# A change to a kernel

A Trainium2 kernel in raw Bass. Each change is traced through the code before it is run; then its result is given, and at the end why.

## The inputs

From the reference program:

~~~python
kernel_name = 'mk_gps_d1_gnn_r16_cf8a9a'
~~~

The reference program's inputs, by name, type and shape:

~~~text
x: float32 [6250, 256]
src: int32 [100000]
dst: int32 [100000]
L0_gnn_W1: float32 [256, 256]
L0_gnn_b1: float32 [256]
L0_gnn_W2: float32 [256, 256]
L0_gnn_b2: float32 [256]
L0_mix_Wq: float32 [256, 256]
L0_mix_Wkv: float32 [512, 256]
L0_mix_Wproj: float32 [256, 256]
L0_mix_bproj: float32 [256]
L0_ffn_Wr: float32 [256, 8]
L0_ffn_br: float32 [8]
L0_ffn_ln_g: float32 [8, 256]
L0_ffn_ln_b: float32 [8, 256]
L0_ffn_W1: float32 [8, 256, 1024]
L0_ffn_b1: float32 [8, 1024]
L0_ffn_W2: float32 [8, 1024, 256]
L0_ffn_b2: float32 [8, 256]
~~~

## The kernel

This version passes the check below. Parts that the changes do not touch are left out, as marked.

~~~python
import concourse.bass as bass
from concourse import mybir
from contextlib import ExitStack
F32 = mybir.dt.float32
F32R = mybir.dt.float32r
I32 = mybir.dt.int32
BF16 = mybir.dt.bfloat16
ALU = mybir.AluOpType
ACT = mybir.ActivationFunctionType
AX = mybir.AxisListType
DVE_ENGINE = mybir.EngineType.DVE
P = 128
N, D, E = 6250, 256, 100000
NT = -(-N // P)
TAIL = N - (NT - 1) * P
ET = -(-E // P)
EPAD = ET * P - E
PAD_DST = 1 << 14
# ... lines 19 to 24 stand in the diff
SG = -(-STEPS // P)
OFFROW = 20
HEADS, HD = 8, 32
NX, HID = 8, 1024
KC = D // P
HC = HID // P
TS = 256
FT = (2 * N + NX * (TS - 1)) // TS
SC = FT * TS // P
# ... lines 34 to 39 left out
O_G = O_B1 + HC
O_B = O_G + KC
O_B2 = O_B + KC
SP_P, SP_W = 125, 800
assert SP_P * SP_W == E
XCH = 7
XIN = NT // XCH
# ... lines 47 to 52 left out
def gps_layer(nc, x, src, dst, wqkv, wproj, bproj, gw1, gb1, gw2, gb2, wr, br, wide, vectors, out):
    whole = ExitStack()
    sems = {}
    def sem(name):
        if name not in sems:
            sems[name] = nc.alloc_semaphore(name=name)
        return sems[name]
# ... lines 60 to 65 left out
    def dram(name, shape, dt):
        return nc.dram_tensor(name, shape, dt, kind="Internal").ap()
    def sb(ctx, name, shape, dt=F32):
        return ctx.enter_context(nc.sbuf_tensor(name, shape, dt))
# ... lines 70 to 73 left out
    def link(eng, s, ins):
        tallies[s] = tallies.get(s, 0) + 1
        ins.then_inc(sem(s), 1)
        eng.wait_ge(sem(s), tallies[s])
    e_dst = dram("edges_dst", [ET * P, 1], I32)
# ... lines 79 to 85 stand in the diff
    e_dst_rows = e_dst.rearrange("(t p) o -> t (p o)", p=P)
    e_src_rows = e_src.rearrange("(t p) o -> t (p o)", p=P)
    def by_turn(eng, body):
        body(0, 0, True)
        body(1, 1, True)
        with eng.Fori(1, NT // 2) as n:
            body(n * 2, 0, False)
            body(n * 2 + 1, 1, False)
        body(NT - 1, 0, False)
    with whole, nc.allow_non_contiguous_dma("a few columns of one word"):
        node = sb(whole, "node", [P, BLOCKS, D])
        ident = sb(whole, "ident", [P, P])
        ones = sb(whole, "ones", [P, P])
        dis = sb(whole, "dis", [P, BLOCKS])
        valid = sb(whole, "valid", [P, NT])
        w_qkv = sb(whole, "w_qkv", [P, KC, 3 * D])
        w_proj = sb(whole, "w_proj", [P, KC, D])
        w_g = [sb(whole, f"w_g{i}", [P, KC, D]) for i in range(2)]
        b_g = [sb(whole, f"b_g{i}", [P, D]) for i in range(2)]
        b_proj = sb(whole, "b_proj", [P, D])
        w_r = sb(whole, "w_r", [P, KC, NX])
# ... lines 107 to 117 stand in the diff
        srcs = sb(steps_ctx, "srcs", [P, SG * P], I32)
        offs = sb(steps_ctx, "offs", [1, NT * OFFROW], I32)
# ... lines 120 to 123 left out
        with ExitStack() as ph:
# ... lines 125 to 136 left out
            base = sb(ph, "base", [SP_P, 1])
# ... lines 138 to 143 left out
            with nc.Block() as block:
# ... lines 145 to 159 left out
                def _(pool):
                    pool.memset(ones[:, :], 1.0).then_inc(sem("consts"), 1)
# ... lines 162 to 168 left out
                    pool.affine_select(out=ident[:, :], in_=ident[:, :], compare_op=ALU.not_equal, fill=1.0, base=0,
                                       pattern=[[-1, P]], channel_multiplier=1).then_inc(sem("consts"), 1)
                    pool.affine_select(out=tri[:, :], in_=ones[:, :], compare_op=ALU.is_gt, fill=0.0, base=0,
                                       pattern=[[1, P]], channel_multiplier=-1).then_inc(sem("consts"), 1)
                    pool.affine_select(out=valid[:, :], in_=valid[:, :], compare_op=ALU.is_gt, fill=0.0, base=N,
                                       pattern=[[-P, NT]], channel_multiplier=-1).then_inc(sem("consts"), 1)
                    pool.affine_select(out=hmask[:, :, :], in_=hmask[:, :, :], compare_op=ALU.is_ge, fill=0.0, base=0,
                                       pattern=[[P, KC], [-HD, HEADS]], channel_multiplier=1).then_inc(sem("consts"), 1)
                    pool.wait_ge(sem("consts"), 10)
                    pool.affine_select(out=hmask[:, :, :], in_=hmask[:, :, :], compare_op=ALU.is_gt, fill=0.0, base=HD,
                                       pattern=[[-P, KC], [HD, HEADS]], channel_multiplier=-1).then_inc(sem("consts"), 1)
                @block.vector
                def _(v):
# ... lines 182 to 186 left out
                    v.memset(node[:, NT - 1:BLOCKS, :], 0.0).then_inc(sem("tail0"), 1)
# ... lines 188 to 196 left out
                def _(t):
                    t.wait_ge(sem("consts"), 11)
                    t.wait_ge(sem("viol"), 1)
                    t.matmul(ps[0][0:1, 0:1], viol[:, :], ones[0:SP_P, 0:1], start=True, stop=True).then_inc(sem("viol_sum"), 1)
            with nc.Block() as block:
# ... lines 202 to 206 left out
                def _(v):
                    unordered = v.value_load(flag[0:1, 0:1], min_val=0, max_val=1)
                    with v.If(unordered > 0):
# ... lines 210 to 214 left out
                        with v.Fori(0, NT) as b:
                            n = b * per + done
                            v.tensor_scalar(mask[:, :], b_f[:, 0:SP_W], bcur[:, :], None, ALU.is_equal).then_inc(sem("ord2"), 1)
                            v.wait_ge(sem("ord2"), n + 1)
                            v.tensor_tensor_scan(scan[:, :], onesr[:, :], mask[:, :], 0.0, ALU.mult, ALU.add).then_inc(sem("ord2"), 1)
# ... lines 220 to 222 left out
                            v.tensor_tensor(shift[:, :], ps[0][0:SP_P, 0:1], base[:, :], ALU.add).then_inc(sem("ord2"), 1)
                            v.wait_ge(sem("ord2"), n + 3)
                            v.scalar_tensor_tensor(scan[:, :], scan[:, :], shift[:, :], mask[:, :], ALU.add, ALU.mult).then_inc(sem("ord2"), 1)
                            v.wait_ge(sem("ord2"), n + 4)
                            v.tensor_tensor(rank[:, :], rank[:, :], scan[:, :], ALU.add).then_inc(sem("ord2"), 1)
                            v.tensor_tensor(base[:, :], base[:, :], ps[1][0:SP_P, 0:1], ALU.add).then_inc(sem("ord2"), 1)
# ... lines 229 to 232 left out
                def _(t):
                    unordered = t.value_load(flag[0:1, 0:1], min_val=0, max_val=1)
                    with t.If(unordered > 0):
                        with t.Fori(0, NT) as b:
                            t.wait_ge(sem("ord_tot"), b + 1)
                            t.matmul(ps[0][0:SP_P, 0:1], tri[0:SP_P, 0:SP_P], viol[:, :], start=True, stop=True)
                            t.matmul(ps[1][0:SP_P, 0:1], ones[0:SP_P, 0:SP_P], viol[:, :], start=True, stop=True).then_inc(sem("ord_sum"), 1)
# ... lines 240 to 257 left out
        with ExitStack() as ph:
# ... lines 259 to 277 left out
            dist2 = sb(ph, "dist2", [P, 2, P], BF16)
# ... lines 279 to 282 left out
            stat = sb(ph, "stat", [P, NT, 6])
            mv = sb(ph, "mv", [P, NT, 2])
# ... lines 285 to 307 left out
            with nc.Block() as block:
# ... lines 309 to 336 left out
                def _(pool):
# ... lines 338 to 346 left out
                    for g in range(SG):
                        pool.wait_ge(sem("t_i"), g + 1)
                        at = bass.IndirectOffsetOnAxis(ap=t_i[:, g:g + 1], axis=0)
                        pool.indirect_dma_start(rows_i[:, 0, g, :], None, e_dst_rows, at).then_inc(sem("rows_d"), 16)
                    for g in range(SG):
                        at = bass.IndirectOffsetOnAxis(ap=t_i[:, g:g + 1], axis=0)
# ... lines 353 to 355 left out
                    def one_hots(i, q, is_first):
                        if not (is_first and q == 0):
                            pool.wait_ge(sem("onehot_p"), i * PER_P)
                        pool.tensor_copy(d_col[:, :], dloc[:, bass.ds(i * SPI + OF_P[0][0], PER_P)]).then_inc(sem("d_col"), 1)
                        pool.wait_ge(sem("d_col"), i + 1)
                        for h, (lo, hi) in enumerate(OF_P):
                            if not is_first:
                                pool.wait_ge(sem("counted"), i * 2 + h - 3)
                            pool.nop(nofuse=True)
                            for k in range(lo, hi):
                                d = k - OF_P[0][0]
                                pool.tensor_scalar(onehot[:, q, k, :], iota_b[:, :], d_col[:, d:d + 1], None,
                                                   ALU.is_equal).then_inc(sem("onehot_p"), 1)
# ... lines 369 to 395 left out
                                v.bn_stats(stat[:, t, :], node[:, t, :]).then_inc(sem("stat"), 1)
# ... lines 397 to 402 left out
                    v.wait_ge(sem("stat"), NT)
                    for t in range(NT):
                        v.bn_aggr(mv[:, t, :], stat[:, t, :]).then_inc(sem("mv"), 1)
                    v.wait_ge(sem("mv"), NT)
                    v.tensor_scalar(rstd[:, :], mv[:, :, 1], LN_EPS, None, ALU.add).then_inc(sem("var"), 1)
# ... lines 408 to 412 left out
                    def one_hots(i, q, is_first):
                        for h, (lo, mid) in enumerate(OF_V):
                            if not is_first:
                                v.wait_ge(sem("counted"), i * 2 + h - 3)
                            v.tensor_tensor(onehot[:, q, lo:mid, :], iota_b[:, None, :].to_broadcast([P, mid - lo, P]),
                                            dloc[:, bass.ds(i * SPI + lo, mid - lo), None].to_broadcast([P, mid - lo, P]),
                                            ALU.is_equal).then_inc(sem("onehot_v"), 1)
                        if not (is_first and q == 0):
                            keep_counts(i - 1, 1 - q)
# ... lines 422 to 491 left out
                    a.wait_ge(sem("var"), 1)
# ... lines 493 to 495 left out
                    def one_hots(i, q, is_first):
                        if not (is_first and q == 0):
                            a.wait_ge(sem("onehot_a"), i * PER_A)
                        for h, k in enumerate(OF_A):
                            a.activation(dist2[:, h, :], iota_b[:, :], ACT.Square, scale=-1.0,
                                         bias=dloc[:, bass.ds(i * SPI + k, 1)]).then_inc(sem("dist2"), 1)
                        if is_first and q == 0:
                            a.wait_ge(sem("nmr"), 1)
                        row = node[:, bass.ds(i, 1), :].rearrange("p o d -> p (o d)")
                        a.activation(row, row, ACT.Identity, scale=rstd[:, bass.ds(i, 1)], bias=nmr[:, bass.ds(i, 1)]
                                     ).then_inc(sem("normed"), 1)
                        for h, k in enumerate(OF_A):
                            a.wait_ge(sem("dist2"), i * PER_A + h + 1)
                            if not is_first:
                                a.wait_ge(sem("counted"), i * 2 + h - 3)
                            a.activation(onehot[:, q, k, :], dist2[:, h, :], ACT.Relu, scale=-1.0, bias=ones[:, 0:1]
                                         ).then_inc(sem("onehot_a"), 1)
# ... lines 513 to 533 left out
        def stage_indices(a, layer, i, part, is_first=False):
# ... lines 535 to 568 left out
        def dense(ap):
            return ap.rearrange("p o d -> p (o d)")
        def tile(buf, t):
            return dense(buf[:, bass.ds(t, 1), :])
# ... lines 573 to 708 left out
        def conv_scalar(a, layer, more=None, lag=LAG):
            def scale(n, q):
# ... lines 711 to 714 left out
            def body(n, q, has):
                if has(-1):
                    scale(n + 1, 1 - q)
                if has(0):
                    a.wait_ge(sem(f"c_t{layer}"), n + 1)
                    later(a, f"c_m{layer}", n - 1, n, 2)
                    a.activation(aggt[q][:, :], ps_t[q][:, :], ACT.Copy).then_inc(sem(f"c_at{layer}"), 1)
                if has(2):
                    a.wait_ge(sem(f"c_z{layer}"), n - 1)
                    later(a, f"c_h{layer}", n - 3, n, 4)
                    a.activation(ez[q][:, :], zz[q][:, :], ACT.Exp).then_inc(sem(f"c_e{layer}"), 1)
# ... lines 726 to 729 left out
        def conv_tensor(t, layer, more=None, lag=LAG):
# ... lines 731 to 749 left out
        def conv_vector(v, layer, n, q, has):
            if has(1):
# ... lines 752 to 754 left out
                v.tensor_tensor(zz[1 - q][:, :].rearrange("p (h d) -> p h d", h=2),
                                ps_z[1 - q][:, :].rearrange("p (h d) -> p h d", h=2),
                                b_g[layer][:, None, :].to_broadcast([P, 2, D]), ALU.add).then_inc(sem(f"c_z{layer}"), 1)
            if has(2):
                v.wait_ge(sem(f"c_e{layer}"), n - 1)
                v.tensor_scalar(ez[q][:, :], ez[q][:, :], 1.0, -1.0, ALU.min, ALU.add).then_inc(sem(f"c_k{layer}"), 1)
                v.wait_ge(sem(f"c_k{layer}"), n - 1)
# ... lines 762 to 777 stand in the diff
                @block.sync
                def _(sp):
                    def body(n, q, has):
                        if has(2):
                            sp.wait_ge(sem("c_u0"), n - 1)
                            sp.dma_start(table[1][bass.ds((n - 2) * 2 * P, 2 * P), :].rearrange("(h p) d -> p h d", p=P),
                                         pair(accv, n - 2)).then_inc(sem("tab1"), 16)
# ... lines 785 to 803 left out
                def _(a):
                    a.wait_ge(sem("ctx_w"), 1)
                    a.activation(ctx_q[:, :, :].rearrange("p c o -> p (c o)"), ps_m[:, :], ACT.Copy).then_inc(sem("ctx_s"), 1)
# ... lines 807 to 810 left out
        with ExitStack() as ph:
# ... lines 812 to 827 left out
            with nc.Block() as block:
# ... lines 829 to 859 left out
                def _(a):
                    for part in range(len(QSTAGE)):
                        stage_indices(a, 1, 0, part, True)
                    def one(i, is_first, is_last=False):
                        if not is_first:
                            a.wait_ge(sem("a_t"), i)
                        a.activation(qc[:, :], tile(node, i), ACT.Copy).then_inc(sem("a_qc"), 1)
# ... lines 867 to 874 left out
                        a.activation(whi[:, :], wraw[:, :], ACT.Copy).then_inc(sem("w_hi"), 1)
# ... lines 876 to 881 left out
                        a.activation(mixb[:, :], ps_o[:, 0:D], ACT.Copy).then_inc(sem("a_mix"), 1)
# ... lines 883 to 890 left out
                def _(v):
                    def one(i, is_first, is_last):
# ... lines 893 to 899 left out
                        for k in range(SPI):
# ... lines 901 to 918 left out
                            if k == 15:
# ... lines 920 to 922 left out
                                v.tensor_tensor(tile(node, i), xb[:, :], b_proj[:, :], ALU.add).then_inc(sem("a_xadd"), 1)
                                v.wait_ge(sem("a_xadd"), i + 1)
                                v.wait_ge(sem("a_mix"), i + 1)
                                v.tensor_tensor(tile(node, i), tile(node, i), mixb[:, :], ALU.add).then_inc(sem("a_node"), 1)
# ... lines 927 to 964 left out
                    with t.Fori(1, NT) as i:
                        one(i, False)
# ... lines 967 to 988 stand in the diff
            lg = sb(ph, "lg", [P, NT, NX])
            tri = sb(ph, "trif", [P, P])
# ... lines 991 to 993 left out
            starts = sb(ph, "starts", [1, FT])
            ea, eb, ec = (sb(ph, f"route_{n}", [P, NT, NX]) for n in "abc")
            oh = [sb(ph, f"oh{i}", [P, NT, NX]) for i in range(2)]
            top = sb(ph, "top", [P, 2, NT])
            small = sb(ph, "small", [P, NT])
# ... lines 999 to 1007 left out
            ps_t, ps_z, ps_l, ps_a, ps_b = bk[0:2], bk[2:4], bk[4], bk[5], bk[6]
            ps_xt = (ps_a, ps_b)
            with nc.Block() as block:
                @block.sync
                def _(sp):
                    for c in range(XIN):
                        n = XCH - (c == XIN - 1)
                        sp.wait_ge(sem("c_u1"), -(-(c + 1) * XCH // 2))
                        sp.dma_start(sums[1 + c * XCH * P:1 + (c * XCH + n) * P, :].rearrange("(t p) d -> p t d", p=P),
                                     node[:, c * XCH:c * XCH + n, :]).then_inc(sem("f_sums"), 16)
                    sp.dma_start(sums[1 + (NT - 1) * P:1 + N, :], node[0:TAIL, NT - 1, :]).then_inc(sem("f_sums"), 16)
# ... lines 1019 to 1029 stand in the diff
                def _(pool):
                    pool.iota(rev[:, :], pattern=[[-1, NX]], base=NX, channel_multiplier=0,
                              allow_small_or_imprecise_dtypes=True).then_inc(sem("f_c"), 1)
                    pool.iota(starts[:, :], pattern=[[TS, FT]], base=0, channel_multiplier=0,
                              allow_small_or_imprecise_dtypes=True).then_inc(sem("f_c"), 1)
                    pool.memset(keep[:, :, :], 1.0).then_inc(sem("f_c"), 1)
                    pool.memset(one8[:, :], 1.0).then_inc(sem("f_c"), 1)
                    pool.iota(dumpp[:, :, :], pattern=[[P, 2], [0, NT]], base=DUMP, channel_multiplier=1,
# ... lines 1038 to 1044 stand in the diff
                    pool.iota(places[:, :], pattern=[[1, P]], base=0, channel_multiplier=0,
                              allow_small_or_imprecise_dtypes=True).then_inc(sem("f_tags"), 1)
                    pool.wait_ge(sem("f_c"), 6)
                    pool.affine_select(out=keep[:, :, :], in_=keep[:, :, :], compare_op=ALU.not_equal, fill=0.0, base=0,
                                       pattern=[[0, NX], [1, NT]], channel_multiplier=0).then_inc(sem("f_c"), 1)
                    pool.affine_select(out=dumpp[:, :, :], in_=dumpp[:, :, :], compare_op=ALU.is_ge, fill=0.0, base=-N,
                                       pattern=[[0, 2], [P, NT]], channel_multiplier=1).then_inc(sem("f_c"), 1)
                    def body(n, q, has):
                        if has(2):
# ... lines 1054 to 1056 left out
                            pool.tensor_tensor(xs[q][:, :, :], pair(node, n - 2),
                                               hh[q][:, :].rearrange("p (h d) -> p h d", h=2), ALU.add
                                               ).then_inc(sem("f_xs"), 1)
                            pool.wait_ge(sem("f_xs"), n - 1)
                            pool.nop(nofuse=True)
                            pool.tensor_tensor(pair(node, n - 2), pair(node, n - 2),
# ... lines 1063 to 1081 stand in the diff
                        if has(3):
                            a.wait_ge(sem("f_t"), n - 2)
                            later(a, "f_l", n - 4, n, 5)
                            a.activation(xst[1 - q][:, :], ps_xt[1 - q][:, :], ACT.Copy).then_inc(sem("f_at"), 1)
# ... lines 1086 to 1089 left out
                    a.activation(both[:, :], both[:, :], ACT.Sqrt).then_inc(sem("f_std"), 1)
                    a.wait_ge(sem("f_lmax"), 1)
# ... lines 1092 to 1115 stand in the diff
                        ins = t.matmul(ps_l[:, BLOCKS * NX:(BLOCKS + 1) * NX], ones[:, :], w_r[:, c, :],
                                       start=(c == 0), stop=(c == KC - 1))
                    ins.then_inc(sem("f_ws"), 1)
                    def router(n, q, has):
# ... lines 1120 to 1126 left out
                        if has(4):
                            t.wait_ge(sem("f_at"), n - 3)
                            for h in range(2):
                                for c in range(KC):
                                    j = h * KC + c
                                    ins = t.matmul(ps_l[:, bass.ds((n * 2 - 8 + h) * NX, NX)], xst[q][:, j * P:(j + 1) * P],
# ... lines 1133 to 1135 left out
                    t.wait_ge(sem("f_m"), 1)
                    t.wait_ge(sem("f_c"), 6)
# ... lines 1138 to 1153 stand in the diff
                        return ap[:, :, None].to_broadcast([P, NT, NX])
                    def b49(ap):
                        return ap[:, None, :].to_broadcast([P, NT, NX])
                    def body(n, q, has):
                        conv_vector(v, 1, n, q, has)
                        if has(3):
                            v.wait_ge(sem("f_xs"), n - 2)
                            for h in range(2):
                                v.bn_stats(dense(stat[:, bass.ds((n - 3) * 2 + h, 1), :]), xs[1 - q][:, h, :]
# ... lines 1163 to 1172 stand in the diff
                    link(v, "f_v", v.tensor_copy(w_sum[:, :], ps_l[:, BLOCKS * NX:(BLOCKS + 1) * NX]))
                    link(v, "f_v", v.tensor_tensor(eb[:, :, :], b8(mean), b49(w_sum[:, :]), ALU.mult))
                    link(v, "f_v", v.tensor_tensor(lg[:, :, :], ps_l[:, 0:NT * NX].rearrange("p (t e) -> p t e", e=NX),
                                                   eb[:, :, :], ALU.subtract))
                    v.wait_ge(sem("f_std"), 1)
                    link(v, "f_v", v.reciprocal(rstd[:, :], rstd[:, :]))
                    link(v, "f_v", v.tensor_tensor(both[:, :], rstd[:, :], rstd[:, :], ALU.mult))
                    link(v, "f_v", v.tensor_tensor(both[:, :], both[:, :], var, ALU.mult))
                    v.tensor_scalar(both[:, :], both[:, :], LN_EPS, None, ALU.add).then_inc(sem("f_var"), 1)
                    link(v, "f_v", v.tensor_tensor(lg[:, :, :], lg[:, :, :], b8(rstd[:, :]), ALU.mult))
                    link(v, "f_v", v.tensor_tensor(lg[:, :, :], lg[:, :, :], b49(b_r[:, :]), ALU.add))
                    link(v, "f_v", v.tensor_reduce(small[:, :], lg[:, :, :], AX.X, ALU.max))
                    v.tensor_tensor(ea[:, :, :], lg[:, :, :], b8(small[:, :]), ALU.subtract).then_inc(sem("f_lmax"), 1)
                    v.wait_ge(sem("f_std"), 2)
                    link(v, "f_v", v.reciprocal(both[:, :], both[:, :]))
                    link(v, "f_v", v.tensor_tensor(both[:, :], both[:, :], rstd[:, :], ALU.mult))
                    v.scalar_tensor_tensor(nmr[:, :], mean, -1.0, both[:, :], ALU.mult, ALU.mult).then_inc(sem("f_nmr"), 1)
                    v.wait_ge(sem("f_exp"), 1)
                    link(v, "f_v", v.tensor_reduce(small[:, :], ea[:, :, :], AX.X, ALU.add))
                    link(v, "f_v", v.reciprocal(small[:, :], small[:, :]))
                    link(v, "f_v", v.tensor_tensor(ea[:, :, :], ea[:, :, :], b8(small[:, :]), ALU.mult))
                    v.wait_ge(sem("f_c"), 8)
                    for j in range(2):
                        link(v, "f_v", v.tensor_reduce(top[:, j, :], ea[:, :, :], AX.X, ALU.max))
                        link(v, "f_v", v.tensor_tensor(eb[:, :, :], ea[:, :, :], b8(top[:, j, :]), ALU.is_equal))
                        link(v, "f_v", v.tensor_tensor(eb[:, :, :], eb[:, :, :], b49(rev[:, :]), ALU.mult))
                        link(v, "f_v", v.tensor_reduce(small[:, :], eb[:, :, :], AX.X, ALU.max))
                        link(v, "f_v", v.tensor_tensor(oh[j][:, :, :], eb[:, :, :], b8(small[:, :]), ALU.is_equal))
                        if j == 0:
                            link(v, "f_v", v.scalar_tensor_tensor(
                                ea[:, :, :].rearrange("p t e -> p (t e)"), oh[0][:, :, :].rearrange("p t e -> p (t e)"), -4.0,
# ... lines 1204 to 1212 stand in the diff
                    link(v, "f_v", v.tensor_copy(tot[:, :, :], ps_b[:, 0:NT * NX].rearrange("p (t e) -> p e t", e=NX)))
                    flat = "p e t -> p (e t)"
                    link(v, "f_v", v.tensor_tensor_scan(incl[:, :, :].rearrange(flat), keep[:, :, :].rearrange(flat),
                                                        tot[:, :, :].rearrange(flat), 0.0, ALU.mult, ALU.add))
                    link(v, "f_v", v.tensor_scalar(n_f[:, :], incl[:, :, NT - 1], float(TS - 1), None, ALU.add))
                    link(v, "f_v", v.tensor_copy(n_i[:, :], n_f[:, :]))
                    link(v, "f_v", v.tensor_scalar(n_i[:, :], n_i[:, :], -TS, None, ALU.bitwise_and))
                    link(v, "f_v", v.tensor_copy(n_f[:, :], n_i[:, :]))
                    link(v, "f_v", v.tensor_tensor_scan(st[:, :], one8[:, :], n_f[:, :], 0.0, ALU.mult, ALU.add))
                    link(v, "f_v", v.tensor_tensor(st[:, :], st[:, :], n_f[:, :], ALU.subtract))
                    link(v, "f_v", v.tensor_tensor(ge[:, :, :], st[0:1, None, :].to_broadcast([1, FT, NX]),
                                                   starts[:, :, None].to_broadcast([1, FT, NX]), ALU.is_le))
                    link(v, "f_v", v.tensor_reduce(which[:, :], ge[:, :, :], AX.X, ALU.add))
                    v.tensor_scalar(which_i[:, :], which[:, :], 1.0, float(-1), ALU.mult, ALU.add).then_inc(sem("f_which"), 1)
                    link(v, "f_v", v.tensor_tensor(incl[:, :, :], incl[:, :, :], tot[:, :, :], ALU.subtract))
                    link(v, "f_v", v.tensor_tensor(incl[:, :, :], incl[:, :, :], st[:, :, None].to_broadcast([P, NX, NT]), ALU.add))
                    link(v, "f_v", v.tensor_tensor(ea[:, :, :], ps_a[:, 0:NT * NX].rearrange("p (t e) -> p t e", e=NX),
                                                   incl[:, :, :].rearrange("p e t -> p t e"), ALU.add))
                    for j in range(2):
                        link(v, "f_v", v.tensor_tensor(eb[:, :, :], ea[:, :, :], oh[j][:, :, :], ALU.mult))
# ... lines 1233 to 1255 stand in the diff
                    link(v, "f_v", v.tensor_tensor(slot_sum[:, :], every, slot_no[:, :], ALU.add))
        acc_ctx.close()
        with ExitStack() as ph:
            ctx_name[0] = "ffn"
# ... lines 1260 to 1266 stand in the diff
            xh = sb(ph, "xh", [P, KC, TS], F32R)
            xl = sb(ph, "xl", [P, KC, TS], F32R)
            hr = sb(ph, "hr", [P, 4, TS])
            hh = [sb(ph, f"hhi{i}", [P, HC, TS], F32R) for i in range(2)]
            hl = [sb(ph, f"hlo{i}", [P, HC, TS], F32R) for i in range(2)]
            ys = [sb(ph, f"ys{i}", [P, 2, D]) for i in range(2)]
# ... lines 1273 to 1286 left out
            with nc.Block() as block:
# ... lines 1288 to 1321 left out
                def _(a):
                    def scaled(n, q, is_first):
# ... lines 1324 to 1327 left out
                        for c in range(KC):
                            a.activation(xe[:, c, :], ps_x[:, c * TS:(c + 1) * TS], ACT.Identity,
                                         scale=vec[q][:, O_G + c:O_G + c + 1], bias=vec[q][:, O_B + c:O_B + c + 1]
                                         ).then_inc(sem("e_xe"), 1)
                    def one(n, q, is_first, is_last):
                        for m in range(HC):
# ... lines 1334 to 1336 left out
                            a.activation(hr[:, m % 4, :], ps_h[m % 4][:, 0:TS], ACT.Gelu,
                                         bias=vec[q][:, O_B1 + m:O_B1 + m + 1]).then_inc(sem("e_g"), 1)
# ... lines 1339 to 1343 left out
                def _(v):
                    def split_x(n, q, is_first):
# ... lines 1346 to 1350 left out
                        v.tensor_tensor(xl[:, :, :], xe[:, :, :], xh[:, :, :].bitcast(F32), ALU.subtract).then_inc(sem("e_xs"), 1)
                    def one(n, q, is_first, is_last):
                        if not is_first:
                            v.wait_ge(sem("e_y"), n - 1)
                        for m in range(HC):
                            v.wait_ge(sem("e_g"), n * HC + m + 1)
                            v.tensor_copy(hh[q][:, m, :], hr[:, m % 4, :]).then_inc(sem("e_hs"), 1)
# ... lines 1358 to 1366 left out
                                v.wait_ge(sem(f"e_add{h}"), (n - 1) * 16)
                        v.tensor_tensor(ys[q][:, :, :], ps_y[:, :].rearrange("p (h d) -> p h d", h=2),
# ... lines 1369 to 1376 stand in the diff
                @block.gpsimd
                def _(pool):
                    def gather(n, q, is_first):
# ... lines 1380 to 1383 left out
                        pool.nop(nofuse=True)
                        for h in range(2):
# ... lines 1386 to 1392 stand in the diff
                            for h in range(2):
                                pool.wait_ge(sem(f"e_add{h}"), n * 16)
# ... lines 1395 to 1397 left out
                        pool.nop(nofuse=True)
                        for h in range(2):
                            pool.indirect_dma_start(sums, bass.IndirectOffsetOnAxis(ap=g_sum[q][:, h:h + 1], axis=0),
# ... lines 1401 to 1406 stand in the diff
                        pool.wait_ge(sem(f"e_add{h}"), FT * 16)
                @block.tensor
                def _(t):
                    def transposes(n, q, is_first):
                        t.wait_ge(sem(f"rows_{q}"), (n - q) * 16 + 32)
# ... lines 1412 to 1418 left out
                    def one(n, q, is_first, is_last):
                        t.wait_ge(sem("e_xs"), n * 2 + 2)
                        t.wait_ge(sem(f"load_{q}"), (n - q) * 24 + 48)
                        for m in range(HC):
                            if not (is_first and q == 0 and m < 4):
                                t.wait_ge(sem("e_g"), n * HC + m - 3)
                            for c in range(KC):
                                at = slice(c * HID + m * P, c * HID + (m + 1) * P)
# ... lines 1427 to 1434 left out
                        for h in range(2):
                            for m in range(HC):
                                if h == 0:
                                    t.wait_ge(sem("e_hs"), (n * HC + m) * 2 + 2)
                                at = slice(O_W2 + m * D, O_W2 + (m + 1) * D)
# ... lines 1440 to 1485 left out
~~~

## The check

Each version is built for the chip and then run in the instruction-level simulator with its race detector on. The run must end, and the outputs must be finite and agree with the reference within bounds. A version can fail by a data race, a semaphore race, a deadlock, NaN or inf, wrong values, a read of memory that it has not written, or a refusal by the build. The simulator fills memory that was never written with NaN and refuses most reads of bytes that still belong to an earlier tile.

## Change 1, to the kernel above

~~~diff
--- before.py
+++ after.py
@@ -19,6 +19,8 @@
 SPI = 17
 STEPS = NT * SPI
 assert STEPS >= ET + NT - 1
+DX = D + 4
+MID = NT * P // 2
 BLOCKS = NT + STEPS - (ET + NT - 1)
 PAIRS = BLOCKS // 2
 assert BLOCKS % 2 == 0 and PAIRS % 2 == 0
@@ -79,7 +81,7 @@
     e_src = dram("edges_src", [ET * P, 1], I32)
     off_d = dram("step_offsets", [SG * P], I32)
     table = [dram(f"rows_layer{i}", [n * P, D], F32) for i, n in enumerate((NT, BLOCKS))]
-    rows_x = dram("rows_x", [1 + NT * P, D], F32)
+    rows_x = dram("rows_x", [1 + NT * P, DX], F32)
     sums = dram("sums", [1 + N + TS, D], F32)
     w_hi = dram("w_hi", [P, NT * SPLIT], F32)
     w_lo = dram("w_lo", [P, NT * SPLIT], F32)
@@ -107,11 +109,12 @@
         b_r = sb(whole, "b_r", [P, NX])
         slot_row = sb(whole, "slot_row", [P, SC], I32)
         slot_sum = sb(whole, "slot_sum", [P, SC], I32)
-        slot_w = sb(whole, "slot_w", [P, SC])
+        slot_pick = sb(whole, "slot_pick", [P, SC, 2])
         which_i = sb(whole, "which_i", [1, FT], I32)
         acc_ctx = ExitStack()
         acc = sb(acc_ctx, "acc", [P, BLOCKS * D])
         accv = acc[:, :].rearrange("p (t d) -> p t d", d=D)
+        xnv = acc[:, 0:NT * DX].rearrange("p (t d) -> p t d", d=DX)
         steps_ctx = ExitStack()
         iota_n = sb(steps_ctx, "iota_n", [P, P])
         dloc = sb(steps_ctx, "dloc", [P, SG * P])
@@ -762,16 +765,13 @@
                 later(v, f"c_u{layer}", n - 3, n, 4)
                 v.scalar_tensor_tensor(hh[q][:, :], zz[q][:, :], 0.0, ez[q][:, :], ALU.max, ALU.add
                                        ).then_inc(sem(f"c_h{layer}"), 1)
-        def conv_buffers(ph, layer):
-            two = range(2)
-            return ([sb(ph, f"sc{layer}_{q}", [P, 2, D]) for q in two],
-                    [sb(ph, f"aggt{layer}_{q}", [P, 2 * D]) for q in two],
-                    [sb(ph, f"zz{layer}_{q}", [P, 2 * D]) for q in two],
-                    [sb(ph, f"ez{layer}_{q}", [P, 2 * D]) for q in two],
-                    [sb(ph, f"hh{layer}_{q}", [P, 2 * D]) for q in two])
+        def conv_views(whole_buf):
+            part = [whole_buf[:, i, :] for i in range(10)]
+            return ([p.rearrange("p (h d) -> p h d", h=2) for p in part[0:2]], part[2:4], part[4:6], part[6:8], part[8:10])
         with ExitStack() as ph:
             ctx_name[0] = "c0"
-            sc, aggt, zz, ez, hh = conv_buffers(ph, 0)
+            work = sb(ph, "work0", [P, 10, 2 * D])
+            sc, aggt, zz, ez, hh = conv_views(work)
             bk = banks(ph, 5)
             ps_t, ps_z, ps_m = bk[0:2], bk[2:4], bk[4]
             with nc.Block() as block:
@@ -967,22 +967,27 @@
         steps_ctx.close()
         with ExitStack() as ph:
             ctx_name[0] = "route"
-            sc, aggt, zz, ez, hh = conv_buffers(ph, 1)
+            work = sb(ph, "work1", [P, 14, 2 * D])
+            sc, aggt, zz, ez, hh = conv_views(work)
+            xs = [work[:, 10 + q, :].rearrange("p (h d) -> p h d", h=2) for q in range(2)]
+            xst = [work[:, 12 + q, :] for q in range(2)]
+            flat_work = work[:, :, :].rearrange("p b n -> p (b n)")
+            n_hi = 2 * XCH * SC
+            hi_hot = [flat_work[:, q * n_hi:(q + 1) * n_hi].rearrange("p (u s) -> p u s", s=SC) for q in range(2)]
+            lo_hot = [sb(ph, f"lo_hot{q}", [P, 2, XCH, P], F32R) for q in range(2)]
+            hi_id = [sb(ph, f"hi_id{q}", [P, 2, XCH, SC], F32R) for q in range(2)]
             pos_i, hi_i, lo_i = (sb(ph, n, [P, 2, NT], I32) for n in ("pos_i", "hi_i", "lo_i"))
-            hi_f, lo_f = (sb(ph, n, [P, 2, NT]) for n in ("hi_f", "lo_f"))
+            hi_c = sb(ph, "hi_c", [P, XIN, 2 * XCH])
+            lo_c = sb(ph, "lo_c", [P, XIN, 2 * XCH])
             places = sb(ph, "places", [P, P])
             nmr = sb(ph, "nmr", [P, NT])
-            at_place = sb(ph, "at_place", [P, 2, 2, P])
-            at_col = sb(ph, "at_col", [P, 2, 2, 2, SC])
-            dist2 = sb(ph, "dist2f", [P, P])
-            lo_col = sb(ph, "lo_col", [P, 1])
-            slot_no = sb(ph, "slot_no", [P, SC])
+            slot_no, slot_one = sb(ph, "slot_no", [P, SC]), sb(ph, "slot_one", [P, SC])
+            slot_any = sb(ph, "slot_any", [P, SC])
             spare = sb(ph, "spare", [P, FT, 2])
-            tags = sb(ph, "tags", [P, NT, 2, 2])
-            xs = [sb(ph, f"xs{q}", [P, 2, D]) for q in range(2)]
-            xst = [sb(ph, f"xst{q}", [P, 2 * D]) for q in range(2)]
+            tags, ids = sb(ph, "tags", [P, NT]), sb(ph, "ids", [P, NT])
+            mean2, gap, sq = (sb(ph, f"{n}f", [P, NT]) for n in ("mean2", "gap", "sq"))
+            mean_f, var_f = sb(ph, "mean_f", [P, NT]), sb(ph, "var_f", [P, NT])
             stat = sb(ph, "statf", [P, BLOCKS, 6])
-            mv = sb(ph, "mvf", [P, NT, 2])
             rstd = sb(ph, "rstdf", [P, NT])
             both = sb(ph, "both", [P, NT])
             w_sum = sb(ph, "w_sum", [P, NX])
@@ -1019,11 +1024,12 @@
                     sp.wait_ge(sem("c_u1"), PAIRS)
                     sp.dma_start(sums[1 + N:1 + N + TS, :].rearrange("(t p) d -> p t d", p=P),
                                  node[:, BLOCKS - 2:BLOCKS, :]).then_inc(sem("f_sums"), 16)
-                    sp.dma_start(rows_x[0:1, :], node[0:1, BLOCKS - 1, :]).then_inc(sem("f_rows"), 16)
+                    sp.dma_start(rows_x[0:1, :], acc[0:1, (BLOCKS - 2) * D:(BLOCKS - 2) * D + DX]).then_inc(sem("f_rows"), 16)
+                    sp.wait_ge(sem("f_w"), 3)
                     for c in range(XIN):
                         sp.wait_ge(sem("f_xn2"), (c + 1) * XCH)
                         sp.dma_start(rows_x[1 + c * XCH * P:1 + (c + 1) * XCH * P, :].rearrange("(t p) d -> p t d", p=P),
-                                     accv[:, c * XCH:(c + 1) * XCH, :]).then_inc(sem("f_rows"), 16)
+                                     xnv[:, c * XCH:(c + 1) * XCH, :]).then_inc(sem("f_rows"), 16)
                     sp.wait_ge(sem("f_sums"), (XIN + 2) * 16)
                     sp.wait_ge(sem("f_rows"), (XIN + 1) * 16)
                 @block.gpsimd
@@ -1038,7 +1044,7 @@
                               allow_small_or_imprecise_dtypes=True).then_inc(sem("f_c"), 1)
                     pool.affine_select(out=tri[:, :], in_=ones[:, :], compare_op=ALU.is_gt, fill=0.0, base=0,
                                        pattern=[[1, P]], channel_multiplier=-1).then_inc(sem("f_c"), 1)
-                    pool.iota(tags[:, :, :, :], pattern=[[P, NT], [0, 4]], base=1, channel_multiplier=1,
+                    pool.iota(tags[:, :], pattern=[[P, NT]], base=-MID, channel_multiplier=1,
                               allow_small_or_imprecise_dtypes=True).then_inc(sem("f_tags"), 1)
                     pool.iota(spare[:, :, :], pattern=[[0, FT], [P, 2]], base=1 + N, channel_multiplier=1,
                               allow_small_or_imprecise_dtypes=True).then_inc(sem("f_tags"), 1)
@@ -1063,19 +1069,6 @@
                                                hh[q][:, :].rearrange("p (h d) -> p h d", h=2), ALU.add
                                                ).then_inc(sem("c_u1"), 1)
                     slots(pool, body)
-                    pool.wait_ge(sem("f_lo"), 2)
-                    pool.wait_ge(sem("f_tags"), 3)
-                    def one_hots(i, q, is_first):
-                        if not (is_first and q == 0):
-                            pool.wait_ge(sem("f_at_p"), i)
-                        pool.tensor_copy(lo_col[:, :], lo_f[:, 1, bass.ds(i, 1)]).then_inc(sem("f_lo_col"), 1)
-                        pool.wait_ge(sem("f_lo_col"), i + 1)
-                        if not is_first:
-                            pool.wait_ge(sem("f_inv"), i - 1)
-                        pool.nop(nofuse=True)
-                        pool.tensor_scalar(at_place[:, q, 1, :], places[:, :], lo_col[:, :], None, ALU.is_equal
-                                           ).then_inc(sem("f_at_p"), 1)
-                    by_turn(pool, one_hots)
                 @block.scalar
                 def _(a):
                     def copies(n, q, has):
@@ -1092,24 +1085,22 @@
                     a.activation(ea[:, :, :], ea[:, :, :], ACT.Exp).then_inc(sem("f_exp"), 1)
                     a.wait_ge(sem("f_nmr"), 1)
                     a.wait_ge(sem("c_u1"), PAIRS)
+                    a.wait_ge(sem("f_rows"), 16)
                     with a.Fori(0, XIN) as c:
                         for k in range(XCH):
                             i = c * XCH + k
-                            a.activation(tile(accv, i), tile(node, i), ACT.Identity, scale=both[:, bass.ds(i, 1)],
+                            a.activation(dense(xnv[:, bass.ds(i, 1), 0:D]), tile(node, i), ACT.Identity, scale=both[:, bass.ds(i, 1)],
                                          bias=nmr[:, bass.ds(i, 1)]).then_inc(sem("f_xn2"), 1)
-                    a.wait_ge(sem("f_lo"), 2)
-                    a.wait_ge(sem("f_tags"), 3)
-                    def one_hots(i, q, is_first):
-                        if not (is_first and q == 0):
-                            a.wait_ge(sem("f_at_a"), i)
-                        a.activation(dist2[:, :], places[:, :], ACT.Square, scale=-1.0, bias=lo_f[:, 0, bass.ds(i, 1)]
-                                     ).then_inc(sem("f_d2"), 1)
-                        a.wait_ge(sem("f_d2"), i + 1)
-                        if not is_first:
-                            a.wait_ge(sem("f_inv"), i - 1)
-                        a.activation(at_place[:, q, 0, :], dist2[:, :], ACT.Relu, scale=-1.0, bias=ones[:, 0:1]
-                                     ).then_inc(sem("f_at_a"), 1)
-                    by_turn(a, one_hots)
+                    a.wait_ge(sem("f_ids"), 1)
+                    for c in range(XIN):
+                        a.wait_ge(sem("f_hot"), c + 1)
+                        if c >= 2:
+                            a.wait_ge(sem("f_inv"), c - 1)
+                        for k in range(XCH):
+                            i = c * XCH + k
+                            a.activation(hi_id[c % 2][:, :, k, :],
+                                         hi_hot[c % 2][:, k::XCH, :], ACT.Copy, scale=ids[:, i:i + 1]
+                                         ).then_inc(sem("f_hid"), 1)
                 @block.tensor
                 def _(t):
                     for c in range(KC):
@@ -1138,16 +1129,15 @@
                     m = ec[:, :, :].rearrange("p t e -> p (t e)")
                     t.matmul(ps_a[:, 0:NT * NX], tri[:, :], m, start=True, stop=True)
                     t.matmul(ps_b[:, 0:NT * NX], ones[:, :], m, start=True, stop=True).then_inc(sem("f_cnt"), 1)
-                    def slots_of(i, q, is_first):
-                        for s in ("f_col", "f_at_a", "f_at_p"):
-                            t.wait_ge(sem(s), i + 1)
-                        for j in range(2):
-                            ins = t.matmul(ps_z[0][:, 0:2 * SC], at_place[:, q, j, :],
-                                           at_col[:, q, j, :, :].rearrange("p v s -> p (v s)"),
-                                           start=is_first and q == 0 and j == 0,
-                                           stop=isinstance(i, int) and i == NT - 1 and j == 1, skip_group_check=True)
+                    for c in range(XIN):
+                        t.wait_ge(sem("f_lot"), c + 1)
+                        t.wait_ge(sem("f_hid"), (c + 1) * XCH)
+                        for k in range(XCH):
+                            for j in range(2):
+                                ins = t.matmul(ps_z[j][:, 0:SC], lo_hot[c % 2][:, j, k, :], hi_id[c % 2][:, j, k, :],
+                                               start=(c == 0 and k == 0), stop=(c == XIN - 1 and k == XCH - 1),
+                                               skip_group_check=True)
                         ins.then_inc(sem("f_inv"), 1)
-                    by_turn(t, slots_of)
                 @block.vector
                 def _(v):
                     def b8(ap):
@@ -1163,10 +1153,15 @@
                                            ).then_inc(sem("f_s"), 1)
                     slots(v, body, 3)
                     v.wait_ge(sem("f_s"), BLOCKS)
-                    for t in range(NT):
-                        v.bn_aggr(mv[:, t, :], stat[:, t, :]).then_inc(sem("f_mv"), 1)
-                    v.wait_ge(sem("f_mv"), NT)
-                    mean, var = mv[:, :, 0], mv[:, :, 1]
+                    v.tensor_tensor(mean2[:, :], stat[:, 0:NT, 1], stat[:, 0:NT, 4], ALU.add).then_inc(sem("f_mv"), 1)
+                    v.tensor_tensor(gap[:, :], stat[:, 0:NT, 1], stat[:, 0:NT, 4], ALU.subtract).then_inc(sem("f_mv"), 1)
+                    v.tensor_tensor(sq[:, :], stat[:, 0:NT, 2], stat[:, 0:NT, 5], ALU.add).then_inc(sem("f_mv"), 1)
+                    v.wait_ge(sem("f_mv"), 3)
+                    link(v, "f_v", v.scalar_tensor_tensor(gap[:, :], gap[:, :], float(D) / 4.0, gap[:, :], ALU.mult, ALU.mult))
+                    link(v, "f_v", v.tensor_tensor(sq[:, :], sq[:, :], gap[:, :], ALU.add))
+                    link(v, "f_v", v.tensor_scalar(var_f[:, :], sq[:, :], 1.0 / D, None, ALU.mult))
+                    link(v, "f_v", v.tensor_scalar(mean_f[:, :], mean2[:, :], 0.5, None, ALU.mult))
+                    mean, var = mean_f[:, :], var_f[:, :]
                     v.tensor_scalar(rstd[:, :], var, LN_EPS, None, ALU.add).then_inc(sem("f_var"), 1)
                     v.wait_ge(sem("f_ws"), 1)
                     v.wait_ge(sem("f_l"), PAIRS)
@@ -1204,9 +1199,11 @@
                                 ea[:, :, :].rearrange("p t e -> p (t e)"), ALU.mult, ALU.add))
                     link(v, "f_v", v.tensor_tensor(small[:, :], top[:, 0, :], top[:, 1, :], ALU.add))
                     link(v, "f_v", v.reciprocal(small[:, :], small[:, :]))
-                    v.wait_ge(sem("f_tags"), 3)
+                    v.wait_ge(sem("f_rows"), 16)
+                    v.memset(xnv[:, :, D:DX], 0.0).then_inc(sem("f_w"), 1)
+                    v.wait_ge(sem("f_w"), 1)
                     for j in range(2):
-                        v.tensor_tensor(tags[:, :, j, 1], top[:, j, :], small[:, :], ALU.mult).then_inc(sem("f_w"), 1)
+                        v.tensor_tensor(xnv[:, :, D + j], top[:, j, :], small[:, :], ALU.mult).then_inc(sem("f_w"), 1)
                     link(v, "f_v", v.tensor_tensor(ec[:, :, :], oh[0][:, :, :], oh[1][:, :, :], ALU.add))
                     v.tensor_tensor(ec[:, :, :], ec[:, :, :], b8(valid[:, :]), ALU.mult).then_inc(sem("f_m"), 1)
                     v.wait_ge(sem("f_cnt"), 1)
@@ -1233,23 +1230,36 @@
                         link(v, "f_v", v.tensor_reduce(small[:, :], eb[:, :, :], AX.X, ALU.add))
                         link(v, "f_v", v.tensor_tensor(small[:, :], small[:, :], valid[:, :], ALU.mult))
                         link(v, "f_v", v.tensor_tensor(pos_i[:, j, :], small[:, :], dumpp[:, j, :], ALU.add))
+                    v.wait_ge(sem("f_tags"), 3)
+                    v.scalar_tensor_tensor(ids[:, :], tags[:, :], 0.0, tags[:, :], ALU.is_ge, ALU.add).then_inc(sem("f_ids"), 1)
+                    link(v, "f_v", v.tensor_scalar(hi_i[:, :, :], pos_i[:, :, :], 7, None, ALU.arith_shift_right))
+                    v.tensor_copy(hi_c[:, :, :].rearrange("p c (j t) -> p j c t", j=2),
+                                  hi_i[:, :, :].rearrange("p j (c t) -> p j c t", c=XIN)).then_inc(sem("f_hi"), 1)
                     link(v, "f_v", v.tensor_scalar(lo_i[:, :, :], pos_i[:, :, :], P - 1, None, ALU.bitwise_and))
-                    v.tensor_copy(lo_f[:, :, :], lo_i[:, :, :]).then_inc(sem("f_lo"), 2)
-                    link(v, "f_v", v.tensor_scalar(hi_i[:, :, :], pos_i[:, :, :], 7, None, ALU.arith_shift_right))
-                    link(v, "f_v", v.tensor_copy(hi_f[:, :, :], hi_i[:, :, :]))
-                    v.wait_ge(sem("f_w"), 2)
-                    def columns(i, q, is_first):
-                        if not is_first:
-                            v.wait_ge(sem("f_inv"), i - 1)
-                        for j in range(2):
-                            for c in range(2):
-                                ins = v.tensor_scalar(at_col[:, q, j, c, :], places[:, 0:SC], hi_f[:, j, bass.ds(i, 1)],
-                                                      tags[:, bass.ds(i, 1), j, c], ALU.is_equal, ALU.mult)
-                        ins.then_inc(sem("f_col"), 1)
-                    by_turn(v, columns)
-                    v.wait_ge(sem("f_inv"), NT)
-                    link(v, "f_v", v.tensor_copy(slot_no[:, :], ps_z[0][:, 0:SC]))
-                    v.tensor_copy(slot_w[:, :], ps_z[0][:, SC:2 * SC])
+                    link(v, "f_v", v.tensor_copy(lo_c[:, :, :].rearrange("p c (j t) -> p j c t", j=2),
+                                                 lo_i[:, :, :].rearrange("p j (c t) -> p j c t", c=XIN)))
+                    v.wait_ge(sem("f_hi"), 1)
+                    for c in range(XIN):
+                        if c >= 2:
+                            v.wait_ge(sem("f_hid"), (c - 1) * XCH)
+                        v.tensor_tensor(hi_hot[c % 2][:, :, :], places[:, None, 0:SC].to_broadcast([P, 2 * XCH, SC]),
+                                        hi_c[:, c, :, None].to_broadcast([P, 2 * XCH, SC]), ALU.is_equal).then_inc(sem("f_hot"), 1)
+                        if c >= 2:
+                            v.wait_ge(sem("f_inv"), c - 1)
+                        v.tensor_tensor(lo_hot[c % 2][:, :, :, :].rearrange("p j t l -> p (j t) l"),
+                                        places[:, None, :].to_broadcast([P, 2 * XCH, P]),
+                                        lo_c[:, c, :, None].to_broadcast([P, 2 * XCH, P]),
+                                        ALU.is_equal).then_inc(sem("f_lot"), 1)
+                    v.wait_ge(sem("f_inv"), XIN)
+                    for j in range(2):
+                        v.tensor_scalar(slot_pick[:, :, j], ps_z[j][:, 0:SC], 0.0, None, ALU.not_equal).then_inc(sem("f_pick"), 1)
+                    link(v, "f_v", v.tensor_copy(slot_one[:, :], ps_z[0][:, 0:SC]))
+                    link(v, "f_v", v.tensor_tensor(slot_one[:, :], slot_one[:, :], ps_z[1][:, 0:SC], ALU.add))
+                    link(v, "f_v", v.scalar_tensor_tensor(slot_no[:, :], slot_one[:, :], 0.0, slot_one[:, :], ALU.is_lt, ALU.add))
+                    v.wait_ge(sem("f_pick"), 2)
+                    link(v, "f_v", v.tensor_tensor(slot_any[:, :], slot_pick[:, :, 0], slot_pick[:, :, 1], ALU.add))
+                    link(v, "f_v", v.scalar_tensor_tensor(slot_no[:, :], slot_any[:, :], float(MID), slot_no[:, :],
+                                                          ALU.mult, ALU.add))
                     v.tensor_copy(slot_row[:, :], slot_no[:, :])
                     every = spare[:, :, :].rearrange("p n h -> p (n h)")
                     link(v, "f_v", v.scalar_tensor_tensor(every, slot_no[:, :], 0.0, every, ALU.is_equal, ALU.mult))
@@ -1260,7 +1270,9 @@
             wh = [sb(ph, f"wh{i}", [P, WIDE], F32R) for i in range(2)]
             wl = [sb(ph, f"wl{i}", [P, WIDE], F32R) for i in range(2)]
             vec = [sb(ph, f"vec{i}", [P, SMALL]) for i in range(2)]
-            xr = [sb(ph, f"xr{i}", [P, 2, D]) for i in range(2)]
+            xr = [sb(ph, f"xr{i}", [P, 2, DX]) for i in range(2)]
+            w_two = sb(ph, "w_two", [P, 2, 2])
+            w_slot = [sb(ph, f"w_slot{i}", [P, 2]) for i in range(2)]
             g_row = [sb(ph, f"g_row{i}", [P, 2], I32) for i in range(2)]
             g_sum = [sb(ph, f"g_sum{i}", [P, 2], I32) for i in range(2)]
             xe = sb(ph, "xe", [P, KC, TS])
@@ -1369,8 +1381,9 @@
                                         vec[q][:, None, O_B2:O_B2 + D].to_broadcast([P, 2, D]), ALU.add
                                         ).then_inc(sem("e_yb"), 1)
                         v.wait_ge(sem("e_yb"), n + 1)
+                        v.wait_ge(sem("e_w"), n + 1)
                         for h in range(2):
-                            ins = v.tensor_scalar(ys[q][:, h, :], ys[q][:, h, :], slot_w[:, bass.ds(n * 2 + h, 1)], None, ALU.mult)
+                            ins = v.tensor_scalar(ys[q][:, h, :], ys[q][:, h, :], w_slot[q][:, h:h + 1], None, ALU.mult)
                         ins.then_inc(sem("e_ys"), 1)
                     split_x(0, 0, True)
                     pairs(v, one)
@@ -1386,7 +1399,16 @@
                             pool.indirect_dma_start(xr[q][:, h, :], None, rows_x,
                                                     bass.IndirectOffsetOnAxis(ap=g_row[q][:, h:h + 1], axis=0)
                                                     ).then_inc(sem(f"rows_{q}"), 16)
+                    def weigh(n, q):
+                        pool.wait_ge(sem(f"rows_{q}"), (n - q) * 16 + 32)
+                        pool.tensor_tensor(w_two[:, :, :], xr[q][:, :, D:D + 2], slot_pick[:, bass.ds(n * 2, 2), :], ALU.mult
+                                           ).then_inc(sem("e_w2"), 1)
+                        pool.wait_ge(sem("e_w2"), n + 1)
+                        pool.tensor_tensor(w_slot[q][:, :], w_two[:, :, 0], w_two[:, :, 1], ALU.add).then_inc(sem("e_w"), 1)
+                        pool.wait_ge(sem("e_w"), n + 1)
                     def one(n, q, is_first, is_last):
+                        if not (isinstance(n, int) and n + 1 >= FT):
+                            weigh(n + 1, 1 - q)
                         if not (isinstance(n, int) and n + 3 >= FT):
                             gather(n + 3, 1 - q, False)
                         if not (is_first and q == 0):
@@ -1401,6 +1423,7 @@
                                                     ys[q][:, h, :], None, compute_op=ALU.add).then_inc(sem(f"e_add{h}"), 16)
                     gather(0, 0, True)
                     gather(1, 1, True)
+                    weigh(0, 0)
                     gather(2, 0, False)
                     pairs(pool, one, 2)
                     for h in range(2):
~~~

### Trace

1. The diff, in order.
 - Constants: DX = 260, MID = 3136.
 - `rows_x` rows widen to 260 words. `slot_w` becomes `slot_pick` [P, SC, 2]. `xnv` is a 260-pitch view of `acc`.
 - The conv buffers become views of `work0` (10 parts) and `work1` (14 parts). `hi_hot` overlays `work1`. `lo_hot` and `hi_id` are new F32R tiles.
 - Sync: row 0 of `rows_x` now comes from `acc`, and a wait `f_w` 3 is added.
 - Pool, Scalar, Tensor and Vector: the per-tile one-hot loops become 7 chunks on `f_hot`, `f_hid`, `f_lot`, `f_inv`. `ids` is signed. Statistics are combined by hand.
 - FFN: `xr` widens, and `weigh` on Pool feeds `w_slot` through `e_w2` and `e_w`.

2. Sizes. NT = 49, STEPS = 833, ET = 782, so BLOCKS = 49+833-830 = 52 and PAIRS = 26. FT = 14540//256 = 56, SC = 112, XIN = XCH = 7. `xnv` needs 49*260 = 12740 words, and `acc` has 13312. The row 0 source is 12800 to 13060, inside `acc` and past `xnv`. Bounds hold.

3. Is the row 0 source written? It covers acc blocks 50 and 51. The table[1] DMA in c0 reads `pair(accv, n - 2)` over the pairs, and the layer 1 conv works pair by pair over the same 52 blocks, so those blocks hold finite values. Row 0 need not be zero: an empty slot has `slot_pick` 0 in both columns, so its weight is finite times 0.

4. Who overwrites `acc`, and when? The row 0 DMA follows `c_u1` PAIRS, when every conv pair is finished. Vector waits `f_rows` 16 before the memset of columns 256 to 259, and Scalar waits it before writing columns 0 to 255. Can another DMA fill those 16? The next one waits `f_w` 3 and `f_xn2` 7, both behind those waits. No other increment can meet them. `f_w` counts 1 for the memset, then 2 and 3 for the weights. The final `f_rows` 128 wait precedes `acc_ctx.close()`.

5. Statistics. Fields 1 and 4 are used as half means, 2 and 5 as sums of squares, with halves of 128. The combined sum adds gap² * 256/4, which is `float(D) / 4.0`. Dividing by D gives the variance, and half of the mean sum gives the mean. `f_mv` 3 precedes the first read, and each later result is linked.

6. Overlay. `n_hi` = 2*7*112 = 1568, so the two `hi_hot` buffers use words 0 to 3135 of 7168, which are parts 0 to 6 (`sc`, `aggt`, `zz`, `ez[0]`). Could a conv reader still be active? Vector has waited `f_l` PAIRS, which follows Tensor's conv work, and `c_e` for Scalar's reads of `zz`. Vector's own reads come earlier in its queue, and its `f_v` links before the chunk loop wait on later Vector results, which covers them. `hh` (parts 8, 9), `xs` and `xst` lie above the overlay. Ordered.

7. Chunk loop. At c=0 Vector writes hot0 and lot0, Scalar makes 7 copies (`f_hid` 7), and Tensor runs 14 matmuls (`f_inv` 1). At c=2 Vector waits `f_hid` 7 and `f_inv` 1, both from chunk 0, and Scalar waits `f_inv` 1 before reusing `hi_id[0]`. At c=6 the waits are `f_hid` 35 and `f_inv` 5, exactly chunk 4. No wait depends on a later chunk. Matmuls complete in program order, so one increment on the last covers all 14, as the Trainium skill says for the tensor engine.

8. Indexing. `hi_hot[:, k::XCH, :]` picks u = k and k+7, that is j = 0 and 1. For k=6 these are 6 and 13. `hi_c` is laid out c, (j t), with node tile c*7+t, matching `ids[:, i]`. Out[lo, hi] lands in `ps_z[j]`, one bank per j. `start` is once per bank at c=0, k=0, so no open group shares a bank.

9. Values. Tags run from -3136 to 3135, and ids from -3136 to -1 and 1 to 3136. The magnitude fits 12 bits, which suits the F32R operands, and each cell receives at most one id. Decoding: -3136 becomes -3135, plus 3136 gives 1. -1 becomes 0 and then 3136. 1 becomes 3137. 3136 becomes 6272. Empty gives 0. All equal the node row plus one. `slot_pick` reads PSUM by `not_equal`, and `f_pick` 2 precedes the sum. Negative zeros compare equal to zero.

10. Operands. Vector writes F32R into `lo_hot` and Scalar writes `hi_id`, so the F32R matmul inputs come from rounding producers. Pool's new operations touch SBUF only. `ACT.Copy` takes a [P,1] scale here; the Trainium skill describes scale as an immediate or a pointer operand, and gives no refusal. `dense(xnv[:, bass.ds(i, 1), 0:D])` merges a size 1 dimension of pitch 260 with 256. The size 1 stride is immaterial in hardware; a builder that objects cannot be seen here.

11. Space in the route phase, bytes per partition. The persistent tiles come to about 72148, `acc` 53248, `work1` 28672, `lo_hot` 14336 and `hi_id` 12544, total 180948. The small tiles that are printed or inferable come to about 25600, giving about 206500. The usable space is about 212992, and some tile shapes are left out. It fits with about 6 KiB to spare. FFN grows only by tens of bytes, plus `slot_pick`.

12. FFN. `weigh(0, 0)` waits `rows_0` 32, its two gathers, and `gather(2, 0)` is issued only after `e_w` 1. In `one(0)`, `weigh(1, 1)` waits `rows_1` 32, then gather 3 follows. A middle trip, `one(1)`: `weigh(2, 0)` waits 2*16+32 = 64, and gather 4 comes after. Last, `weigh(55, 1)` waits 54*16+32 = 896 = 28 gathers * 32. Every Pool read of `xr` ends before its buffer is refilled.

13. Is `w_slot[q]` overwritten under Vector? `weigh(n + 2)` sits in `one(n + 1)`, after `one(n)` scattered `ys[q]`. That scatter needs `e_ys` n+1, which Vector raises after reading `w_slot[q]`. The wait's own line is left out. A cycle? `e_w` n+1 is raised at the start of `one(n - 1)`, before any need of tile n's output. None appears. `w_two` is protected by the trailing `e_w` wait.

14. Of the removed waits, `f_lo`, `f_lo_col`, `f_at_a`, `f_at_p`, `f_col` and `f_d2` go together with their increments, and `f_tags` 3 is now awaited before `ids`, `places` and `spare` are read.

15. Forecast: no fault follows from the printed lines. The riskiest new access is the overwriting of `acc` through `xnv`, closed by `a.wait_ge(sem("f_rows"), 16)` and Vector's same wait. Residual doubt lies with the builder on the merged view and with the space margin.

Verdict before the run: it passes the check (chance of passing: 77 in 100).

### Result

The version passed the check. It also gave the right result on a Trainium2 chip.

## Why change 1 passed

A near version was refused by the build:

~~~text
AssertionError: tensor_tensor on nc.gpsimd: is_equal with in0 dt.float32, in1 dt.float32 and out dt.float32 has no Pool-engine datapath: with a floating-point out the Pool engine runs only pow, or add, subtract and mult on floating-point inputs (neuron-cc: NCC_IBIR766 "the Pool engine only supports pow/add/subtract/mult for float TensorTensor", or NCC_IXCG966 / NCC_IXCG083 when in0 is a 32- or 64-bit integer); use nc.vector.tensor_tensor
  line 1507, in kernel: gps_layer(nc, *args, out)
  line 1035, in gps_layer: @block.gpsimd
  line 1076, in _: pool.tensor_tensor(hi_hot[c % 2][:, 1, :, :], places[:, None, 0:SC].to_broadcast([P, XCH, SC]),
~~~

From that version to this one (the hunks that bear on the fault; 3 others are left out):

~~~diff
--- before.py
+++ after.py
@@ -972,18 +973,17 @@
             xst = [work[:, 12 + q, :] for q in range(2)]
             flat_work = work[:, :, :].rearrange("p b n -> p (b n)")
-            n_lo, n_hi = 2 * XCH * P, 2 * XCH * SC
-            lo_hot = [flat_work[:, q * n_lo:(q + 1) * n_lo].bitcast(F32R).rearrange("p (j t l) -> p j t l", j=2, l=P)
-                      for q in range(2)]
-            hi_id = [flat_work[:, 2 * n_lo + q * n_hi:2 * n_lo + (q + 1) * n_hi].bitcast(F32R).rearrange(
-                "p (j t s) -> p j t s", j=2, s=SC) for q in range(2)]
-            hi_hot = [sb(ph, f"hi_hot{q}", [P, 2, XCH, SC]) for q in range(2)]
+            n_hi = 2 * XCH * SC
+            hi_hot = [flat_work[:, q * n_hi:(q + 1) * n_hi].rearrange("p (u s) -> p u s", s=SC) for q in range(2)]
+            lo_hot = [sb(ph, f"lo_hot{q}", [P, 2, XCH, P], F32R) for q in range(2)]
+            hi_id = [sb(ph, f"hi_id{q}", [P, 2, XCH, SC], F32R) for q in range(2)]
             pos_i, hi_i, lo_i = (sb(ph, n, [P, 2, NT], I32) for n in ("pos_i", "hi_i", "lo_i"))
-            hi_f = sb(ph, "hi_f", [P, 2, NT])
+            hi_c = sb(ph, "hi_c", [P, XIN, 2 * XCH])
             lo_c = sb(ph, "lo_c", [P, XIN, 2 * XCH])
             places = sb(ph, "places", [P, P])
             nmr = sb(ph, "nmr", [P, NT])
             slot_no, slot_one = sb(ph, "slot_no", [P, SC]), sb(ph, "slot_one", [P, SC])
+            slot_any = sb(ph, "slot_any", [P, SC])
             spare = sb(ph, "spare", [P, FT, 2])
-            tags = sb(ph, "tags", [P, NT])
+            tags, ids = sb(ph, "tags", [P, NT]), sb(ph, "ids", [P, NT])
             mean2, gap, sq = (sb(ph, f"{n}f", [P, NT]) for n in ("mean2", "gap", "sq"))
             mean_f, var_f = sb(ph, "mean_f", [P, NT]), sb(ph, "var_f", [P, NT])
@@ -1070,11 +1070,4 @@
                                                ).then_inc(sem("c_u1"), 1)
                     slots(pool, body)
-                    pool.wait_ge(sem("f_hi"), 1)
-                    for c in range(XIN):
-                        if c >= 2:
-                            pool.wait_ge(sem("f_hid"), (c - 1) * XCH)
-                        pool.tensor_tensor(hi_hot[c % 2][:, 1, :, :], places[:, None, 0:SC].to_broadcast([P, XCH, SC]),
-                                           hi_f[:, 1, c * XCH:(c + 1) * XCH, None].to_broadcast([P, XCH, SC]), ALU.is_equal
-                                           ).then_inc(sem("f_hot_p"), 1)
                 @block.scalar
                 def _(a):
@@ -1099,13 +1092,13 @@
                             a.activation(dense(xnv[:, bass.ds(i, 1), 0:D]), tile(node, i), ACT.Identity, scale=both[:, bass.ds(i, 1)],
                                          bias=nmr[:, bass.ds(i, 1)]).then_inc(sem("f_xn2"), 1)
-                    a.wait_ge(sem("f_tags"), 3)
+                    a.wait_ge(sem("f_ids"), 1)
                     for c in range(XIN):
-                        a.wait_ge(sem("f_hot_p"), c + 1)
-                        a.wait_ge(sem("f_hot_v"), c + 1)
+                        a.wait_ge(sem("f_hot"), c + 1)
                         if c >= 2:
                             a.wait_ge(sem("f_inv"), c - 1)
                         for k in range(XCH):
                             i = c * XCH + k
-                            a.activation(hi_id[c % 2][:, :, k, :], hi_hot[c % 2][:, :, k, :], ACT.Copy, scale=tags[:, i:i + 1]
+                            a.activation(hi_id[c % 2][:, :, k, :],
+                                         hi_hot[c % 2][:, k::XCH, :], ACT.Copy, scale=ids[:, i:i + 1]
                                          ).then_inc(sem("f_hid"), 1)
                 @block.tensor
@@ -1238,20 +1231,21 @@
                         link(v, "f_v", v.tensor_tensor(small[:, :], small[:, :], valid[:, :], ALU.mult))
                         link(v, "f_v", v.tensor_tensor(pos_i[:, j, :], small[:, :], dumpp[:, j, :], ALU.add))
+                    v.wait_ge(sem("f_tags"), 3)
+                    v.scalar_tensor_tensor(ids[:, :], tags[:, :], 0.0, tags[:, :], ALU.is_ge, ALU.add).then_inc(sem("f_ids"), 1)
                     link(v, "f_v", v.tensor_scalar(hi_i[:, :, :], pos_i[:, :, :], 7, None, ALU.arith_shift_right))
-                    v.tensor_copy(hi_f[:, :, :], hi_i[:, :, :]).then_inc(sem("f_hi"), 1)
+                    v.tensor_copy(hi_c[:, :, :].rearrange("p c (j t) -> p j c t", j=2),
+                                  hi_i[:, :, :].rearrange("p j (c t) -> p j c t", c=XIN)).then_inc(sem("f_hi"), 1)
                     link(v, "f_v", v.tensor_scalar(lo_i[:, :, :], pos_i[:, :, :], P - 1, None, ALU.bitwise_and))
                     link(v, "f_v", v.tensor_copy(lo_c[:, :, :].rearrange("p c (j t) -> p j c t", j=2),
                                                  lo_i[:, :, :].rearrange("p j (c t) -> p j c t", c=XIN)))
                     v.wait_ge(sem("f_hi"), 1)
-                    v.wait_ge(sem("f_tags"), 3)
                     for c in range(XIN):
-                        at = slice(c * XCH, (c + 1) * XCH)
                         if c >= 2:
                             v.wait_ge(sem("f_hid"), (c - 1) * XCH)
-                        v.tensor_tensor(hi_hot[c % 2][:, 0, :, :], places[:, None, 0:SC].to_broadcast([P, XCH, SC]),
-                                        hi_f[:, 0, at, None].to_broadcast([P, XCH, SC]), ALU.is_equal).then_inc(sem("f_hot_v"), 1)
+                        v.tensor_tensor(hi_hot[c % 2][:, :, :], places[:, None, 0:SC].to_broadcast([P, 2 * XCH, SC]),
+                                        hi_c[:, c, :, None].to_broadcast([P, 2 * XCH, SC]), ALU.is_equal).then_inc(sem("f_hot"), 1)
                         if c >= 2:
                             v.wait_ge(sem("f_inv"), c - 1)
-                        v.tensor_tensor(lo_hot[c % 2].rearrange("p j t l -> p (j t) l"),
+                        v.tensor_tensor(lo_hot[c % 2][:, :, :, :].rearrange("p j t l -> p (j t) l"),
                                         places[:, None, :].to_broadcast([P, 2 * XCH, P]),
                                         lo_c[:, c, :, None].to_broadcast([P, 2 * XCH, P]),
~~~

The easiest place to break was the engine chosen for the first one-hot. The near version built half of it with `pool.tensor_tensor(hi_hot[c % 2][:, 1, :, :], ...)` and `ALU.is_equal`, float32 in and out, and the build refused exactly that call. The message states the deciding rule: with a floating-point output, Pool `tensor_tensor` runs only pow, or add, subtract and mult on floating-point inputs.

Here the Pool loop is gone. One Vector instruction, `v.tensor_tensor(hi_hot[c % 2][:, :, :], ...)`, compares all 2 * 7 = 14 columns of a chunk. It reads `hi_c` and raises `f_hot`, the one count that Scalar now awaits in place of `f_hot_p` and `f_hot_v`. Scalar reads the merged layout with `hi_hot[c % 2][:, k::XCH, :]`, which picks columns k and k+7.

The Pool `tensor_tensor` calls that this change adds, in `weigh`, are `ALU.mult` and `ALU.add` on float32, which the message allows.

Reuse is ordered by `v.wait_ge(sem("f_hid"), (c - 1) * XCH)`: at c=2 it asks for 7, all of chunk 0's copies.

The trace in hindsight. The forecast was right. Steps 7 and 8 decided the chunk pipeline, and steps 4 and 12 the reuse of `acc` and `xr`.

Step 10 is thin: "Pool's new operations touch SBUF only" checks the memory and not whether Pool runs the operation on float32, which is what the near version broke.

The pass settles for the build the doubts of steps 10 and 11: the scale operand of `ACT.Copy`, the merged view of `xnv`, and space. Step 11's 180948 recounts exactly; its small-tile sum is partly inferred. Steps 3, 6 and 13 lean on left-out conv and scatter lines.

To carry over. When one-hot or other elementwise work is split between engines, check each Pool `tensor_tensor` for its operation and dtypes as well as its memory: the build's message refuses a float32 `is_equal` there and allows add, subtract, mult and pow.
